# A change to a kernel

A Trainium2 kernel in raw Bass. Each change is traced through the code before it is run; then its result is given, and at the end why.

## The inputs

The reference program's inputs, by name, type and shape:

~~~text
r_dense_features: float32 [512, 128]
ids: int32 [512, 26]
tbl_0: float32 [1250, 128]
tbl_1: float32 [12500, 128]
tbl_2: float32 [12500, 128]
tbl_3: float32 [1250, 128]
tbl_4: float32 [1250, 128]
tbl_5: float32 [125000, 128]
tbl_6: float32 [12500, 128]
tbl_7: float32 [12500, 128]
tbl_8: float32 [1000, 128]
tbl_9: float32 [12500, 128]
tbl_10: float32 [1250, 128]
tbl_11: float32 [1000, 128]
tbl_12: float32 [1250, 128]
tbl_13: float32 [1250, 128]
tbl_14: float32 [1000, 128]
tbl_15: float32 [1000, 128]
tbl_16: float32 [1000, 128]
tbl_17: float32 [12500, 128]
tbl_18: float32 [1250, 128]
tbl_19: float32 [12500, 128]
tbl_20: float32 [12500, 128]
tbl_21: float32 [1000, 128]
tbl_22: float32 [1000, 128]
tbl_23: float32 [1000, 128]
tbl_24: float32 [1250, 128]
tbl_25: float32 [1000, 128]
W_top1: float32 [607, 512]
b_top1: float32 [512]
W_top2: float32 [512, 256]
b_top2: float32 [256]
W_top3: float32 [256, 1]
~~~

## The kernel

This version passes the check below.

~~~python
from contextlib import ExitStack
import numpy as np
import concourse.bass as bass
from concourse import mybir
P = 128
TABLES = 26
SLOTS = TABLES + 1
SIDE = SLOTS - 1
QUAD = 32
PER_BANK = 4
PARTS = 3
ONE_HOT = [23, 22, 21, 16, 15, 14, 25]
WHOLE_LOOKUPS = 4
EARLY_LOOKUPS = 6
LOOKUP_P = 125
LOOKUP_CHUNKS = 8
BUFFERS = 3
TILE_GROUPS = [(0, 4), (4, 8), (8, 12), (12, 15), (18, 22)]
LAST_TILE_GROUPS = [(0, 1), (25, 26)]
HALF_GROUPS = [(1, 9), (9, 15), (18, 20), (20, 22)]
KEPT = [(0, 4, 4), (4, 8, 8), (8, 12, 12), (12, 16, 16), (16, 20, 20),
        (20, 22, 22), (22, 24, 24), (24, 25, 26), (25, 26, 26)]
KEPT_BY_VECTOR = 3
PIECES = [(slice(20, SIDE), range(5, 9)), (slice(12, 20), range(3, 5)), (slice(0, 12), range(0))]
KEPT_AT = np.cumsum([0] + [(stop - start) * width for start, stop, width in KEPT]).tolist()
PAIR_BLOCKS = KEPT_AT[-1] // P
assert [run for _, runs in PIECES[::-1] for run in runs] == list(range(KEPT_BY_VECTOR, len(KEPT)))
assert KEPT_AT[-1] == PAIR_BLOCKS * P
F32 = mybir.dt.float32
BF16 = mybir.dt.bfloat16
F16 = mybir.dt.float16
I32 = mybir.dt.int32
ALU = mybir.AluOpType
ACT = mybir.ActivationFunctionType
class Span:
    def __init__(self, tile, late, half=None):
        self.tile, self.half = tile, half
        self.partitions = slice(0, P) if half is None else slice(half * P // 2, (half + 1) * P // 2)
        self.samples = slice(tile * P + self.partitions.start, tile * P + self.partitions.stop)
        self.quads = range(self.partitions.start // QUAD, self.partitions.stop // QUAD)
        self.groups = []
        if half is None:
            last = (25, 26) if late else (25, 27)
            self.groups += [(*slots, self.samples, 1) for slots in TILE_GROUPS + [last]]
        if half == 0:
            self.groups += [(*slots, slice(tile * P, (tile + 1) * P), 1) for slots in LAST_TILE_GROUPS]
        if half is not None:
            self.groups += [(*slots, self.samples, 2) for slots in HALF_GROUPS]
def spans_of(batch):
    tiles = batch // P
    return [Span(t, t >= tiles // 2) for t in range(tiles - 1)] + [Span(tiles - 1, True, half) for half in (0, 1)]
ORDER = """
    busy 50, lookup 0, lookup 1, lookup 2, lookup 3, lookup 4, lookup 5,
    turn 0.0, turn 0.1, late 4.0, turn 0.2, turn 0.3, late 4.1, turn 0.4, turn 0.5, late 4.2,
    hi 6, gram 0, turn 1.0, turn 1.1, late 5.0, dense 0, pairs 0, turn 1.2, layer1 0, layer2 0,
    turn 1.3, turn 1.4, late 5.1, layer3 0, turn 1.5, late 5.2,
    mid 6, lo 6, gram 1, turn 2.0, turn 2.1, late 6.0, dense 1, pairs 1, turn 2.2, layer1 1, turn 2.3, layer2 1,
    turn 2.4, late 6.1, late 6.2, turn 2.5, layer3 1, busy 8,
    gram 2, dense 2, turn 3.2, busy 10, pairs 2, turn 3.0, turn 3.1, busy 7, layer1 2, turn 3.3, layer2 2, turn 3.4,
    turn 3.5, busy 12,
    gram 3, layer3 2, turn 4.0, turn 4.1, busy 12, pairs 3, turn 4.2, busy 4, turn 4.3, busy 7,
    gram 4, dense 3, busy 15, pairs 4, busy 6, layer1 3, layer2 3, busy 14, layer3 3
"""
def steps_in(order):
    for step in order.split(","):
        what, which = step.split()
        first, _, second = which.partition(".")
        yield what, int(first), int(second or 0)
def gathers_of(spans):
    for u, span in enumerate(spans):
        for g, (first, stop, samples, at_once) in enumerate(span.groups):
            for slot in range(max(first, 1), stop, at_once):
                yield u, g, samples, range(slot, slot + at_once)
def dlrm_tower(nc, dense, ids_and_bases, ids_by_table, constants, tables, lookup_bases, w_pairs, w_dense,
               b1, w2, b2, w3, y):
    batch = dense.shape[0]
    hidden1, hidden2 = w_pairs.shape[2], w2.shape[2]
    TILES = batch // P
    UNITS1 = hidden1 // P
    UNITS2 = hidden2 // P
    H1_HALF = UNITS1 // 2
    assert UNITS2 == 2
    SPANS = spans_of(batch)
    STEPS = list(steps_in(ORDER))
    GATHERS = list(gathers_of(SPANS))
    LATE_SAMPLES = slice(batch // 2, batch)
    EARLY_SAMPLES = [slice(0, batch if i < WHOLE_LOOKUPS else LATE_SAMPLES.start) for i in range(EARLY_LOOKUPS)]
    SPANS_TO = [sum(span.tile <= t for span in SPANS) for t in range(TILES)]
    TURN = {(u, g): i for i, (u, g) in enumerate((u, g) for what, u, g in STEPS if what == "turn")}
    with ExitStack() as ctx:
        def sb(name, shape, dt=F32):
            return ctx.enter_context(nc.sbuf_tensor(name, shape, dt))
        def psum(name, shape):
            return ctx.enter_context(nc.psum_tensor(name, shape, F32))
        def sem(name):
            return ctx.enter_context(nc.semaphore(name))
        ids_sb = sb("ids_sb", [P, 2, len(GATHERS)], I32)
        row_at = sb("row_at", [P, len(GATHERS)], I32)
        dense_sb = sb("dense_sb", [P, TILES, P])
        rows = sb("rows", [P, len(GATHERS), P])
        constants_sb = sb("constants_sb", [P, P + LOOKUP_CHUNKS])
        eye = constants_sb[:, 0:P]
        row_numbers = constants_sb[:, P:P + LOOKUP_CHUNKS]
        features = sb("features", [P, batch, SLOTS])
        ids_spread = sb("ids_spread", [P, len(ONE_HOT), batch], I32)
        ids_half = sb("ids_half", [P, 2, batch], F16)
        table_sb = sb("table_sb", [P, 2, LOOKUP_CHUNKS * P])
        table_parts = sb("table_parts", [P, BUFFERS, PARTS, LOOKUP_CHUNKS * P], BF16)
        table_rest = sb("table_rest", [P, LOOKUP_CHUNKS * P])
        chosen = sb("chosen", [P, BUFFERS, LOOKUP_CHUNKS, batch], BF16)
        zeros = sb("zeros", [P, P], BF16)
        products = sb("products", [P, SIDE, QUAD])
        kept = sb("kept", [P, 2, PAIR_BLOCKS * P])
        pairs = sb("pairs", [P, 2, PAIR_BLOCKS, P])
        w_pairs_sb = sb("w_pairs_sb", [P, PAIR_BLOCKS, hidden1])
        w_dense_sb = sb("w_dense_sb", [P, 2, hidden1])
        w_dense_sum = sb("w_dense_sum", [P, hidden1])
        b1_sb = sb("b1_sb", [P, UNITS1])
        w2_sb = sb("w2_sb", [P, UNITS1, hidden2])
        b2_sb = sb("b2_sb", [P, UNITS2])
        w3_sb = sb("w3_sb", [P, UNITS2])
        h1 = sb("h1", [P, UNITS1, P])
        h2 = sb("h2", [P, UNITS2, P])
        y_sb = sb("y_sb", [P, TILES])
        turned_ps = [psum(f"turned_ps{i}", [P, PER_BANK * P]) for i in range(2)]
        gram_ps = psum("gram_ps", [P, 2, QUAD * QUAD // 2])
        gram = gram_ps[:, :, :].rearrange("p b (s m) -> p (b s) m", m=QUAD)
        lookup_ps = [gram_ps[:, i, :] for i in range(2)]
        pairs_bank = psum("pairs_bank", [P, PER_BANK, P])
        pairs_ps = pairs_bank[:, 0:PAIR_BLOCKS, :]
        h1_ps = [psum(f"h1_ps{i}", [P, UNITS1 // 2, P]) for i in range(2)]
        h2_ps = [h1_ps[0][:, 0, :], pairs_bank[:, PAIR_BLOCKS, :]]
        y_ps = h1_ps[1][:, 0, 0:1]
        late_bank = psum("late_bank", [P, PER_BANK * P])
        late_ps = late_bank[:, 0:batch - LATE_SAMPLES.start]
        idle_ps = late_bank[:, PER_BANK * P - P:PER_BANK * P]
        ids_in = sem("ids_in")
        constants_in = sem("constants_in")
        dense_in = sem("dense_in")
        w1_in = sem("w1_in")
        w_rest_in = sem("w_rest_in")
        ids_spread_in = [sem(f"ids_spread_in{i}") for i in range(len(ONE_HOT))]
        table_in = [sem(f"table_in{i}") for i in range(2)]
        gathered = [[sem(f"gathered_{u}_{g}") for g in range(len(span.groups))] for u, span in enumerate(SPANS)]
        row_at_done = sem("row_at_done")
        zeros_set = sem("zeros_set")
        ids_halved = sem("ids_halved")
        chosen_done = sem("chosen_done")
        hi_done = sem("hi_done")
        rest_done = sem("rest_done")
        mid_done = sem("mid_done")
        lo_done = sem("lo_done")
        looked_up = sem("looked_up")
        lookup_copied = sem("lookup_copied")
        looked_up_late = sem("looked_up_late")
        late_copied = sem("late_copied")
        w_dense_summed = sem("w_dense_summed")
        turned = sem("turned")
        features_act = sem("features_act")
        features_dve = sem("features_dve")
        gram_done = sem("gram_done")
        products_done = sem("products_done")
        kept_dve = sem("kept_dve")
        kept_act = sem("kept_act")
        pairs_turned = sem("pairs_turned")
        pairs_copied = sem("pairs_copied")
        h1_done = sem("h1_done")
        h1_relu_act = sem("h1_relu_act")
        h1_relu_dve = sem("h1_relu_dve")
        h2_done = sem("h2_done")
        h2_relu_act = sem("h2_relu_act")
        h2_relu_dve = sem("h2_relu_dve")
        y_done = sem("y_done")
        y_copied = sem("y_copied")
        y_out = sem("y_out")
        def load_table(queue, i):
            first = lookup_bases[i]
            by_partition = tables[first:first + LOOKUP_P * LOOKUP_CHUNKS, :].rearrange("(p c) d -> p (c d)", p=LOOKUP_P)
            for lo, hi in ((0, 112), (112, LOOKUP_P)):
                queue.dma_start(table_sb[lo:hi, i % 2, :], by_partition[lo:hi, :]).then_inc(table_in[i % 2], 16)
        def load_ids_spread(queue, i):
            queue.dma_start(ids_spread[:, i, :],
                            ids_by_table[i:i + 1, :].to_broadcast([P, batch])).then_inc(ids_spread_in[i], 16)
        def blocks(u, g):
            dense_block = [dense_sb[:, SPANS[u].tile, :]] if SPANS[u].groups[g][0] == 0 else []
            return dense_block + [rows[:, i, :] for i, (v, h, _, _) in enumerate(GATHERS) if (v, h) == (u, g)]
        def copy_of_turned(u, g):
            first, stop, samples, _ = SPANS[u].groups[g]
            size = samples.stop - samples.start
            here = turned_ps[TURN[u, g] % 2][:, 0:(stop - first) * size]
            return (features[:, samples, first:stop].rearrange("d s f -> d f s"),
                    here.rearrange("d (f s) -> d f s", s=size))
        def kept_run(u, run):
            start, stop, width = KEPT[run]
            out = kept[SPANS[u].partitions, u % 2, KEPT_AT[run]:KEPT_AT[run + 1]]
            return out.rearrange("s (m n) -> s m n", n=width), products[SPANS[u].partitions, start:stop, 0:width]
        def copies(count, parity):
            return (count + 1 - parity) // 2
        block = ctx.enter_context(nc.Block())
        @block.sync
        def _(sp):
            sp.dma_start(ids_sb[:, :, :], ids_and_bases).then_inc(ids_in, 16)
            load_ids_spread(sp, 0)
            sp.dma_start(constants_sb[:, :], constants).then_inc(constants_in, 16)
            load_table(sp, 0)
            load_table(sp, 1)
            load_ids_spread(sp, 1)
            sp.dma_start(dense_sb[:, :, :], dense.rearrange("(t p) d -> p t d", p=P)).then_inc(dense_in, 16)
            for i in range(2, len(ONE_HOT)):
                load_ids_spread(sp, i)
                sp.wait_ge(rest_done, i - 1)
                load_table(sp, i)
            sp.dma_start(w_dense_sb[:, :, :], w_dense).then_inc(w1_in, 16)
            sp.dma_start(w_pairs_sb[:, :, :], w_pairs).then_inc(w1_in, 16)
            sp.dma_start(b1_sb[:, :], b1).then_inc(w_rest_in, 16)
            sp.dma_start(w2_sb[:, :, :], w2).then_inc(w_rest_in, 16)
            sp.dma_start(b2_sb[:, :], b2).then_inc(w_rest_in, 16)
            sp.dma_start(w3_sb[:, :], w3).then_inc(w_rest_in, 16)
            sp.wait_ge(y_copied, TILES)
            sp.dma_start(y, y_sb[:, :]).then_inc(y_out, 16)
            sp.wait_ge(y_out, 16)
        @block.gpsimd
        def _(pool):
            pool.wait_ge(row_at_done, 1)
            for i, (u, g, _, _) in enumerate(GATHERS):
                pool.indirect_dma_start(
                    out=rows[:, i, :], out_offset=None, in_=tables,
                    in_offset=bass.IndirectOffsetOnAxis(ap=row_at[:, i:i + 1], axis=0),
                ).then_inc(gathered[u][g], 16)
        @block.tensor
        def _(pe):
            def lookup_part(out, i, part, samples, as_chosen=False):
                for c in range(LOOKUP_CHUNKS):
                    if as_chosen:
                        pe.wait_ge(chosen_done, i * LOOKUP_CHUNKS + c + 1)
                    last = nc.tensor.matmul(
                        out, table_parts[0:LOOKUP_P, i % BUFFERS, part, c * P:(c + 1) * P],
                        chosen[0:LOOKUP_P, i % BUFFERS, c, samples],
                        start=part == 0 and c == 0, stop=part == PARTS - 1 and c == LOOKUP_CHUNKS - 1)
                return last
            def lookup(i):
                if i >= 2:
                    pe.wait_ge(lookup_copied, i - 1)
                samples = EARLY_SAMPLES[i]
                for part, ready in enumerate((hi_done, mid_done, lo_done)):
                    pe.wait_ge(ready, i + 1)
                    last = lookup_part(lookup_ps[i % 2][:, samples], i, part, samples, as_chosen=part == 0)
                last.then_inc(looked_up, 1)
            def late_lookup(i, part):
                if i > WHOLE_LOOKUPS and part == 0:
                    pe.wait_ge(late_copied, i - WHOLE_LOOKUPS)
                if i >= EARLY_LOOKUPS:
                    pe.wait_ge((hi_done, mid_done, lo_done)[part], i + 1)
                last = lookup_part(late_ps, i, part, LATE_SAMPLES, as_chosen=i >= EARLY_LOOKUPS and part == 0)
                if part == PARTS - 1:
                    last.then_inc(looked_up_late, 1)
            def turn(u, g):
                i = TURN[u, g]
                if i == 0:
                    pe.wait_ge(constants_in, 16)
                    pe.wait_ge(dense_in, 16)
                gathers = sum((v, h) == (u, g) for v, h, _, _ in GATHERS)
                if gathers:
                    pe.wait_ge(gathered[u][g], 16 * gathers)
                if i >= 2:
                    pe.wait_ge((features_act, features_dve)[i % 2], copies(i, i % 2))
                for k, block_in in enumerate(blocks(u, g)):
                    last = nc.tensor.transpose(turned_ps[i % 2][:, k * P:(k + 1) * P], block_in, eye)
                last.then_inc(turned, 1)
            def gram_of(u):
                span = SPANS[u]
                groups = 1 + max(TURN[u, g] for g in range(len(span.groups)))
                pe.wait_ge(features_act, copies(groups, 0))
                pe.wait_ge(features_dve, copies(groups, 1))
                if u == 0:
                    pe.wait_ge(lookup_copied, EARLY_LOOKUPS)
                if LATE_SAMPLES.start == span.samples.start:
                    pe.wait_ge(late_copied, len(ONE_HOT) - WHOLE_LOOKUPS)
                if u >= 1:
                    pe.wait_ge(products_done, len(PIECES) * (u - (span.half == 1)))
                for j in range(QUAD):
                    for q in span.quads:
                        sample = span.tile * P + q * QUAD + j
                        last = nc.tensor.matmul(
                            gram[q * QUAD:q * QUAD + SIDE, j, 0:SIDE],
                            features[:, sample, 0:SIDE], features[:, sample, 1:SLOTS],
                            start=True, stop=True)
                last.then_inc(gram_done, 1)
            def turn_pairs(u):
                own = SPANS[u].partitions
                if u >= 1:
                    pe.wait_ge(pairs_copied, PAIR_BLOCKS * u)
                if SPANS[u].tile >= 1:
                    pe.wait_ge(h2_relu_dve, SPANS[u].tile)
                pe.wait_ge(kept_act, u + 1)
                pe.wait_ge(kept_dve, u + 1)
                for k in range(PAIR_BLOCKS):
                    last = nc.tensor.transpose(pairs_ps[:, k, own], kept[own, u % 2, k * P:(k + 1) * P], eye[own, own])
                last.then_inc(pairs_turned, 1)
            def layer1_dense(t):
                if t == 0:
                    pe.wait_ge(w1_in, 32)
                    pe.wait_ge(w_dense_summed, 1)
                else:
                    pe.wait_ge(h2_relu_act, t)
                    pe.wait_ge(y_copied, t)
                for c in range(UNITS1):
                    nc.tensor.matmul(h1_ps[c // H1_HALF][:, c % H1_HALF, :], w_dense_sum[:, c * P:(c + 1) * P],
                                     features[:, t * P:(t + 1) * P, 0], start=c % H1_HALF == 0, stop=False,
                                     skip_group_check=True)
            def layer1(t):
                for half in range(2):
                    for k in range(PAIR_BLOCKS):
                        if half == 0:
                            pe.wait_ge(pairs_copied, PAIR_BLOCKS * (SPANS_TO[t] - 1) + k + 1)
                        for c in range(half * H1_HALF, (half + 1) * H1_HALF):
                            last = nc.tensor.matmul(h1_ps[half][:, c % H1_HALF, :],
                                                    w_pairs_sb[:, k, c * P:(c + 1) * P], pairs[:, t % 2, k, :],
                                                    start=False, stop=k == PAIR_BLOCKS - 1, skip_group_check=True)
                    last.then_inc(h1_done, 1)
            def layer2(t):
                if t == 0:
                    pe.wait_ge(w_rest_in, 64)
                for half, ready in enumerate((h1_relu_act, h1_relu_dve)):
                    pe.wait_ge(ready, t + 1)
                    for c in range(UNITS2):
                        for k in range(half * H1_HALF, (half + 1) * H1_HALF):
                            last = nc.tensor.matmul(h2_ps[c], w2_sb[:, k, c * P:(c + 1) * P],
                                                    h1[:, k, :], start=k == 0, stop=k == UNITS1 - 1)
                last.then_inc(h2_done, 1)
            def layer3(t):
                for k, ready in enumerate((h2_relu_act, h2_relu_dve)):
                    pe.wait_ge(ready, t + 1)
                    last = nc.tensor.matmul(y_ps, h2[:, k, :], w3_sb[:, k:k + 1],
                                            start=k == 0, stop=k == UNITS2 - 1)
                last.then_inc(y_done, 1)
            def stay_busy(products, late_lookups):
                pe.wait_ge(zeros_set, 1)
                if late_lookups:
                    pe.wait_ge(late_copied, late_lookups)
                for _ in range(products):
                    nc.tensor.matmul(idle_ps, zeros[:, :], zeros[:, :], start=True, stop=True)
            for step, (what, t, g) in enumerate(STEPS):
                if what == "lookup":
                    lookup(t)
                elif what == "late":
                    late_lookup(t, g)
                elif what == "dense":
                    layer1_dense(t)
                elif what in ("hi", "mid", "lo"):
                    pass
                elif what == "busy":
                    stay_busy(t, sum(before == "late" and part == PARTS - 1 for before, _, part in STEPS[:step]))
                elif what == "turn":
                    turn(t, g)
                elif what == "gram":
                    gram_of(t)
                elif what == "pairs":
                    turn_pairs(t)
                elif what == "layer1":
                    layer1(t)
                elif what == "layer2":
                    layer2(t)
                else:
                    layer3(t)
        @block.scalar
        def _(act):
            def prepare_hi(i):
                b = i % BUFFERS
                act.wait_ge(ids_spread_in[i], 16)
                if i >= 2:
                    act.wait_ge(chosen_done, (i - 1) * LOOKUP_CHUNKS)
                nc.scalar.activation(ids_half[0:LOOKUP_P, i % 2, :], ids_spread[0:LOOKUP_P, i, :],
                                     ACT.Copy).then_inc(ids_halved, 1)
                act.wait_ge(table_in[i % 2], 32 * (i // 2 + 1))
                if i >= BUFFERS:
                    act.wait_ge(looked_up, i - BUFFERS + 1)
                nc.scalar.activation(table_parts[0:LOOKUP_P, b, 0, :], table_sb[0:LOOKUP_P, i % 2, :],
                                     ACT.Copy).then_inc(hi_done, 1)
            def prepare_mid(i):
                act.wait_ge(rest_done, i + 1)
                nc.scalar.activation(table_parts[0:LOOKUP_P, i % BUFFERS, 1, :], table_rest[0:LOOKUP_P, :],
                                     ACT.Copy).then_inc(mid_done, 1)
            def prepare(i):
                prepare_hi(i)
                prepare_mid(i)
            prepare(0)
            prepare(1)
            for what, t, g in STEPS:
                if what == "lookup":
                    if t + 2 < EARLY_LOOKUPS:
                        prepare(t + 2)
                    act.wait_ge(looked_up, t + 1)
                    samples = EARLY_SAMPLES[t]
                    nc.scalar.activation(features[:, samples, ONE_HOT[t] + 1], lookup_ps[t % 2][:, samples],
                                         ACT.Copy).then_inc(lookup_copied, 1)
                elif what == "hi":
                    prepare_hi(t)
                elif what == "mid":
                    prepare_mid(t)
                elif what == "late" and g == PARTS - 1:
                    act.wait_ge(looked_up_late, t - WHOLE_LOOKUPS + 1)
                    nc.scalar.activation(features[:, LATE_SAMPLES, ONE_HOT[t] + 1], late_ps,
                                         ACT.Copy).then_inc(late_copied, 1)
                elif what == "turn" and TURN[t, g] % 2 == 0:
                    act.wait_ge(turned, TURN[t, g] + 1)
                    out, here = copy_of_turned(t, g)
                    nc.scalar.activation(out, here, ACT.Copy).then_inc(features_act, 1)
                elif what == "gram":
                    if t >= 2:
                        act.wait_ge(pairs_turned, t - 1)
                    for piece, (_, runs) in enumerate(PIECES):
                        for run in runs:
                            act.wait_ge(products_done, len(PIECES) * t + piece + 1)
                            out, part = kept_run(t, run)
                            last = nc.scalar.activation(out, part, ACT.Copy)
                    last.then_inc(kept_act, 1)
                elif what == "pairs":
                    own, tile = SPANS[t].partitions, SPANS[t].tile
                    act.wait_ge(pairs_turned, t + 1)
                    if tile >= 2:
                        act.wait_ge(h1_done, 2 * (tile - 1))
                    for k in range(PAIR_BLOCKS):
                        nc.scalar.activation(pairs[:, tile % 2, k, own], pairs_ps[:, k, own],
                                             ACT.Copy).then_inc(pairs_copied, 1)
                elif what == "layer1":
                    if t == 0:
                        act.wait_ge(w_rest_in, 64)
                    else:
                        act.wait_ge(h2_done, t)
                    act.wait_ge(h1_done, 2 * t + 1)
                    for c in range(H1_HALF):
                        last = nc.scalar.activation(h1[:, c, :], h1_ps[0][:, c, :], ACT.Relu, bias=b1_sb[:, c:c + 1])
                    last.then_inc(h1_relu_act, 1)
                elif what == "layer2":
                    if t >= 1:
                        act.wait_ge(y_done, t)
                    act.wait_ge(h2_done, t + 1)
                    nc.scalar.activation(h2[:, 0, :], h2_ps[0], ACT.Relu, bias=b2_sb[:, 0:1]).then_inc(h2_relu_act, 1)
                elif what == "layer3":
                    act.wait_ge(y_done, t + 1)
                    nc.scalar.activation(y_sb[:, t:t + 1], y_ps, ACT.Copy).then_inc(y_copied, 1)
        @block.vector
        def _(dve):
            def choose(i, chunks):
                dve.wait_ge(ids_halved, i + 1)
                if i == 0:
                    dve.wait_ge(constants_in, 16)
                samples = slice(0, batch) if i < EARLY_LOOKUPS else LATE_SAMPLES
                if i >= BUFFERS:
                    dve.wait_ge(looked_up, i - BUFFERS + 1)
                for c in chunks:
                    nc.vector.tensor_scalar(chosen[0:LOOKUP_P, i % BUFFERS, c, samples],
                                            ids_half[0:LOOKUP_P, i % 2, samples],
                                            row_numbers[0:LOOKUP_P, c:c + 1], None,
                                            ALU.is_equal).then_inc(chosen_done, 1)
            def leave_rest(i):
                dve.wait_ge(hi_done, i + 1)
                if i >= 1:
                    dve.wait_ge(lo_done, i)
                nc.vector.tensor_tensor(table_rest[0:LOOKUP_P, :], table_sb[0:LOOKUP_P, i % 2, :],
                                        table_parts[0:LOOKUP_P, i % BUFFERS, 0, :], ALU.subtract).then_inc(rest_done, 1)
            def prepare(i):
                early = LOOKUP_CHUNKS // 2 if i == 0 else 0
                if early:
                    choose(i, range(early))
                leave_rest(i)
                choose(i, range(early, LOOKUP_CHUNKS))
                leave_lo(i)
            def leave_lo(i):
                dve.wait_ge(mid_done, i + 1)
                nc.vector.tensor_tensor(table_parts[0:LOOKUP_P, i % BUFFERS, 2, :], table_rest[0:LOOKUP_P, :],
                                        table_parts[0:LOOKUP_P, i % BUFFERS, 1, :], ALU.subtract).then_inc(lo_done, 1)
            nc.vector.memset(zeros[:, :], 0.0).then_inc(zeros_set, 1)
            dve.wait_ge(ids_in, 16)
            nc.vector.tensor_tensor(row_at[:, :], ids_sb[:, 0, :], ids_sb[:, 1, :], ALU.add).then_inc(row_at_done, 1)
            prepare(0)
            prepare(1)
            for what, t, g in STEPS:
                if what == "lookup":
                    if t + 2 < EARLY_LOOKUPS:
                        prepare(t + 2)
                    elif t + 2 == EARLY_LOOKUPS:
                        dve.wait_ge(w1_in, 32)
                        nc.vector.tensor_tensor(w_dense_sum[:, :], w_dense_sb[:, 0, :], w_dense_sb[:, 1, :],
                                                ALU.add).then_inc(w_dense_summed, 1)
                elif what == "hi":
                    choose(t, range(LOOKUP_CHUNKS))
                elif what == "mid":
                    leave_rest(t)
                elif what == "lo":
                    leave_lo(t)
                elif what == "turn" and TURN[t, g] % 2 == 1:
                    dve.wait_ge(turned, TURN[t, g] + 1)
                    out, here = copy_of_turned(t, g)
                    nc.vector.tensor_copy(out, here).then_inc(features_dve, 1)
                elif what == "gram":
                    dve.wait_ge(gram_done, t + 1)
                    if t >= 1:
                        dve.wait_ge(kept_act, t)
                        dve.wait_ge(kept_dve, t)
                    own = SPANS[t].partitions
                    for cols, _ in PIECES:
                        nc.vector.transpose(products[own, cols, :],
                                            gram[own, :, cols].rearrange("p s m -> p m s")).then_inc(products_done, 1)
                    dve.wait_ge(products_done, len(PIECES) * (t + 1))
                    if t >= 2:
                        dve.wait_ge(pairs_turned, t - 1)
                    for run in range(KEPT_BY_VECTOR):
                        out, part = kept_run(t, run)
                        last = nc.vector.tensor_copy(out, part)
                    last.then_inc(kept_dve, 1)
                elif what == "layer1":
                    if t == 0:
                        dve.wait_ge(w_rest_in, 64)
                    else:
                        dve.wait_ge(h2_done, t)
                    dve.wait_ge(h1_done, 2 * t + 2)
                    for c in range(H1_HALF, UNITS1):
                        last = nc.vector.tensor_scalar(h1[:, c, :], h1_ps[1][:, c - H1_HALF, :],
                                                       b1_sb[:, c:c + 1], 0.0, ALU.add, ALU.max)
                    last.then_inc(h1_relu_dve, 1)
                elif what == "layer2":
                    if t >= 1:
                        dve.wait_ge(y_done, t)
                    dve.wait_ge(h2_done, t + 1)
                    nc.vector.tensor_scalar(h2[:, 1, :], h2_ps[1], b2_sb[:, 1:2], 0.0, ALU.add,
                                            ALU.max).then_inc(h2_relu_dve, 1)
def pairs_weights(w_top1, first_pair):
    out = np.zeros((PAIR_BLOCKS * P, w_top1.shape[1]), w_top1.dtype)
    at = 0
    for start, stop, width in KEPT:
        for m in range(start, stop):
            for n in range(width):
                if n <= m:
                    out[at] = w_top1[first_pair + n * SLOTS - n * (n + 1) // 2 + m - n]
                at += 1
    return out.reshape(PAIR_BLOCKS, P, -1).transpose(1, 0, 2)
def kernel(**inputs):
    import concourse.bacc as bacc
    from concourse.bass_utils import run_bass_kernel_spmd
    a = {name: np.asarray(value) for name, value in inputs.items()}
    batch, dim = a["r_dense_features"].shape
    w1 = a["W_top1"]
    n_pairs = SLOTS * (SLOTS - 1) // 2
    def units_on_partitions(w):
        return w.reshape(w.shape[0] // P, P, -1).transpose(1, 0, 2)
    spans = spans_of(batch)
    bases = np.cumsum([0] + [a[f"tbl_{f}"].shape[0] for f in range(TABLES)])
    gathers = list(gathers_of(spans))
    ids_and_bases = np.zeros((P, 2, len(gathers)), np.int32)
    for i, (_, _, samples, slots) in enumerate(gathers):
        size = samples.stop - samples.start
        for k, slot in enumerate(slots):
            here = slice(k * size, (k + 1) * size)
            ids_and_bases[here, 0, i] = a["ids"][samples, slot - 1]
            ids_and_bases[here, 1, i] = bases[slot - 1]
    laid = {
        "dense": a["r_dense_features"],
        "ids_and_bases": ids_and_bases,
        "ids_by_table": a["ids"][:, ONE_HOT].T,
        "constants": np.concatenate([np.eye(P), np.arange(P * LOOKUP_CHUNKS).reshape(P, LOOKUP_CHUNKS)],
                                    axis=1).astype(np.float32),
        "tables": np.concatenate([a[f"tbl_{f}"] for f in range(TABLES)]),
        "w_pairs": pairs_weights(w1, dim),
        "w_dense": np.stack([w1[:dim], w1[dim + n_pairs:]], axis=1),
        "b1": a["b_top1"].reshape(-1, P).T,
        "w2": units_on_partitions(a["W_top2"]),
        "b2": a["b_top2"].reshape(-1, P).T,
        "w3": units_on_partitions(a["W_top3"])[:, :, 0],
    }
    laid = {name: np.ascontiguousarray(value) for name, value in laid.items()}
    nc = bacc.Bacc("TRN2", target_bir_lowering=False, num_devices=1)
    d = {name: nc.dram_tensor(name, v.shape, mybir.dt.from_np(v.dtype), kind="ExternalInput").ap()
         for name, v in laid.items()}
    y = nc.dram_tensor("y", [P, batch // P], F32, kind="ExternalOutput").ap()
    assert all(a[f"tbl_{f}"].shape[0] == LOOKUP_P * LOOKUP_CHUNKS for f in ONE_HOT)
    dlrm_tower(nc, d["dense"], d["ids_and_bases"], d["ids_by_table"], d["constants"],
               d["tables"], [int(bases[f]) for f in ONE_HOT],
               d["w_pairs"], d["w_dense"], d["b1"], d["w2"], d["b2"], d["w3"], y)
    result = run_bass_kernel_spmd(nc, [laid], core_ids=[0])
    return result.results[0]["y"].T.reshape(batch, 1)
~~~

## The check

Each version is built for the chip and then run in the instruction-level simulator with its race detector on. The run must end, and the outputs must be finite and agree with the reference within bounds. A version can fail by a data race, a semaphore race, a deadlock, NaN or inf, wrong values, a read of memory that it has not written, or a refusal by the build. The simulator fills memory that was never written with NaN and refuses most reads of bytes that still belong to an earlier tile. The race detector takes semaphore waits and drains, with what follows from them, as order. Queue order serves between TensorE's matmuls and transposes, except in the row-tile case below; on another engine it does not order a compute instruction's write after an earlier compute instruction's read, whatever the distance. It also counts as data races, when nothing orders them, two engines on one PSUM bank and 32-partition quadrant, reads included; two matmuls from different row tiles of one tiling mode into one bank and quadrant; and two Pool instructions in which different Q7 cores both read or both write the same 16 partitions, the cores being counted from each operand's start partition. A wait on an engine's compute instruction covers its earlier compute instructions. Most reads of SBUF or PSUM bytes last written under another tensor's name are refused, padding included.

## Change 1, to the kernel above

~~~diff
--- before.py
+++ after.py
@@ -322,9 +322,11 @@
                 if t == 0:
                     pe.wait_ge(w_rest_in, 64)
                 for half, ready in enumerate((h1_relu_act, h1_relu_dve)):
-                    pe.wait_ge(ready, t + 1)
                     for c in range(UNITS2):
                         for k in range(half * H1_HALF, (half + 1) * H1_HALF):
+                            if c == 0:
+                                blocks_ready = H1_HALF if half == 0 else k % H1_HALF + 1
+                                pe.wait_ge(ready, t * H1_HALF + blocks_ready)
                             last = nc.tensor.matmul(h2_ps[c], w2_sb[:, k, c * P:(c + 1) * P],
                                                     h1[:, k, :], start=k == 0, stop=k == UNITS1 - 1)
                 last.then_inc(h2_done, 1)
@@ -430,8 +432,8 @@
                         act.wait_ge(h2_done, t)
                     act.wait_ge(h1_done, 2 * t + 1)
                     for c in range(H1_HALF):
-                        last = nc.scalar.activation(h1[:, c, :], h1_ps[0][:, c, :], ACT.Relu, bias=b1_sb[:, c:c + 1])
-                    last.then_inc(h1_relu_act, 1)
+                        nc.scalar.activation(h1[:, c, :], h1_ps[0][:, c, :], ACT.Relu,
+                                             bias=b1_sb[:, c:c + 1]).then_inc(h1_relu_act, 1)
                 elif what == "layer2":
                     if t >= 1:
                         act.wait_ge(y_done, t)
@@ -517,9 +519,8 @@
                         dve.wait_ge(h2_done, t)
                     dve.wait_ge(h1_done, 2 * t + 2)
                     for c in range(H1_HALF, UNITS1):
-                        last = nc.vector.tensor_scalar(h1[:, c, :], h1_ps[1][:, c - H1_HALF, :],
-                                                       b1_sb[:, c:c + 1], 0.0, ALU.add, ALU.max)
-                    last.then_inc(h1_relu_dve, 1)
+                        nc.vector.tensor_scalar(h1[:, c, :], h1_ps[1][:, c - H1_HALF, :], b1_sb[:, c:c + 1],
+                                                0.0, ALU.add, ALU.max).then_inc(h1_relu_dve, 1)
                 elif what == "layer2":
                     if t >= 1:
                         dve.wait_ge(y_done, t)
~~~

### Trace

**Step 1. Inventory.**
- Hunk 1, `layer2` on TensorE: the single `pe.wait_ge(ready, t + 1)` per half is removed. A wait now sits inside the `k` loop when `c == 0`, with value `t * H1_HALF + blocks_ready`. It touches semaphores `h1_relu_act` and `h1_relu_dve`, buffer `h1`, and outputs `h2_ps[0]` (in the bank of `h1_ps[0]`) and `h2_ps[1]` (in `pairs_bank`).
- Hunk 2, ScalarE `layer1`: each Relu on `h1[:, c, :]` now increments `h1_relu_act`.
- Hunk 3, VectorE `layer1`: each `tensor_scalar` on `h1[:, c, :]` now increments `h1_relu_dve`.

**Step 2. Sizes.** `turned_ps` takes two banks, `gram_ps` two, and `pairs_bank` and `late_bank` one each. `hidden1` is `w_pairs.shape[2]`. Could `h1_ps[0]` and `h1_ps[1]` share a bank? `layer1_dense` issues `start=c % H1_HALF == 0` once in each. In a shared bank the second start would clear the first tensor's bits, and the dense part would be lost to the `start=False` products. ScalarE would also read `h1_ps[0]` during TensorE's half 1 writes. The starting version passes, so the two lie in different banks. The numbers below use H1_HALF = 4, UNITS1 = 8, which fills one 2 KiB bank each; the argument holds for any even split.

**Step 3. Semaphore totals.** ScalarE runs `for c in range(H1_HALF)`: 4 increments per tile, so after tiles 0, 1, 2, 3 the count is 4, 8, 12, 16. VectorE runs `range(H1_HALF, UNITS1)`, also 4 per tile, with the same totals. In `layer2(0)`, half 0 waits for `0*4 + 4 = 4` at each k. Half 1, k = 4, 5, 6, 7, gives `k % H1_HALF + 1` = 1, 2, 3, 4. In `layer2(1)` half 0 waits for 8 and half 1 for 5, 6, 7, 8. In `layer2(3)` half 0 waits for 16 and half 1 for 13 to 16. The last values equal the totals, so no wait asks for more than arrives.

**Step 4. Are other users of these semaphores left on the old unit?** `h1_relu_act` and `h1_relu_dve` are waited on only through the pair in `layer2`. `layer1_dense` uses `h2_relu_act` and `turn_pairs` uses `h2_relu_dve`; these are separate names and still increment once per tile. Both sides of each altered semaphore changed together.

**Step 5. Does count k name block k?** Each semaphore has one incrementing engine. The Trainium skill's PSUM page says the ScalarE and VectorE queues are strict FIFO, and an increment attached to an engine instruction fires at completion. A count of 5 on `h1_relu_dve` during tile 1 therefore means all four writes of tile 0 and the write of `h1[:, 4, :]` for tile 1. The matmul then reads `h1[:, 4, :]`. For k = 7 the count is 8 and the write is `c = 7`. No later tile's increment can satisfy the wait early, since VectorE waits for `h2_done >= t` before tile t's writes and counts are cumulative.

**Step 6. Reads under c = 1.** There is no wait when `c == 1`. Is every block covered? Within a half the `c` loop is outermost, so `c = 0` has already passed all four k of that half; TensorE has waited for the full count before `c = 1, k = 4`. In half 0 the first wait already asks for all four. Closed by `for c in range(UNITS2)` enclosing the `k` loop.

**Step 7. Bank conflict in half 0.** `h2_ps[0]` is `h1_ps[0][:, 0, :]`, the bank ScalarE reads in its Relus, over all four quadrants. A wait for the first block alone would let TensorE write there while ScalarE still reads. `blocks_ready = H1_HALF if half == 0` requires all four Relus complete before the first write. The overwrite of the source of `h1[:, 0, :]` is ordered by the same wait.

**Step 8. Bank conflict in half 1.** This is the new overlap: TensorE writes `h2_ps[0]` with k = 4 while VectorE may still process c = 5, 6, 7. VectorE reads `h1_ps[1]`, another bank, and writes SBUF. TensorE reads `h1[:, 4, :]` while VectorE writes `h1[:, 5, :]`: disjoint bytes. `h2_ps[1]` in `pairs_bank` is touched only in `c = 1`, after the full VectorE count; in half 0 it is touched under the same ordering as before. Is ScalarE reading `pairs_bank` then? `layer1(t)` has waited for `pairs_copied` at `3 * (SPANS_TO[t] - 1) + 3`, and ORDER puts no `pairs` step between `layer1 t` and `layer2 t`, even with `turn` steps in the gap. VectorE's earlier read of `h2_ps[1]` is covered by `h2_relu_dve` in `turn_pairs`.

**Step 9. Next overwrite of `h1_ps[1]`.** `layer3(t)` writes `y_ps` in this bank, and `layer1_dense(t+1)` the whole of it. Both follow `layer2(t)` on TensorE, which has by then passed `h1_relu_dve >= 4(t+1)`, meaning all VectorE reads are complete. The old guarantee survives.

**Step 10. Overwrite of `h1`.** ScalarE and VectorE still wait for `h2_done >= t` before writing tile t. `last.then_inc(h2_done, 1)` remains on the final matmul (half 1, c = 1, k = 7), and TensorE matmuls complete in program order. For t = 0 there is no earlier reader.

**Step 11. Accumulation.** Flags are unchanged: `start=k == 0` opens each output, and `stop` comes at k = 7. The two groups lie in different banks, so neither start clears the other's bits. Waits between matmuls of one group do not alter the sums.

**Step 12. Deadlock and legality.** ScalarE's Relus wait for `h1_done >= 2t+1` and VectorE's for `2t+2`; both come from `layer1(t)`, which TensorE finishes before `layer2(t)`. Nothing in the Relus waits on `h2_done` beyond t. Operands are the same as before. `last` in the other branches is assigned locally before each use, and `layer2` still assigns its own.

**Step 13. Weighing.** No fault was found. The riskiest new access is the half 1, `c == 0` matmul into the `h1_ps[0]` bank while VectorE still works. It is closed by VectorE reading only `h1_ps[1]`, by `blocks_ready = H1_HALF` for ScalarE, and by the per-block count for `h1`. The forecast is a pass.

Verdict before the run: it passes the check (chance of passing: 96 in 100).

### Result

The version passed the check.

## Why change 1 passed

A near version failed with a data race:

~~~text
PsumBankConflict: PSUM bank conflict (core 0): PE WRITE(h1_ps0) and the earlier Activation READ(h1_ps0) both use PSUM bank 5, partitions 0-31, and nothing orders them: the earlier instruction is Activation instruction #43 and engine PE is only synchronized with Activation instructions through #42.
Prior Instruction I-1735 : ACT Activation out=[dt.float32@h1_set+128:[[512, 128], [1, 128]]] in=[dt.float32@h1_ps0_set+128:[[256, 128], [1, 128]], dt.float32@b1_sb_set+1:[[4, 128], [1, 1]], 1, 0] func=ActivationFunctionType.Relu  update:S[h1_relu_act]++1
[cut]
~~~

From that version to this one:

~~~diff
--- before.py
+++ after.py
@@ -326,5 +326,6 @@
                         for k in range(half * H1_HALF, (half + 1) * H1_HALF):
                             if c == 0:
-                                pe.wait_ge(ready, t * H1_HALF + k % H1_HALF + 1)
+                                blocks_ready = H1_HALF if half == 0 else k % H1_HALF + 1
+                                pe.wait_ge(ready, t * H1_HALF + blocks_ready)
                             last = nc.tensor.matmul(h2_ps[c], w2_sb[:, k, c * P:(c + 1) * P],
                                                     h1[:, k, :], start=k == 0, stop=k == UNITS1 - 1)
~~~

The risk lies in `layer2`'s first half. `h2_ps[0]` is `h1_ps[0][:, 0, :]`, so the first matmul writes the bank that ScalarE's Relus read. The line `blocks_ready = H1_HALF if half == 0 else k % H1_HALF + 1` makes TensorE wait for all of that tile's Relus before its first write.

The near version waited for `k % H1_HALF + 1`, which is 1 at k = 0. Its message names the pair: a PE write to `h1_ps0` and Activation #43, with PE synchronized only through #42. Instruction #43 reads at `h1_ps0_set+128` and takes bias `b1_sb_set+1`, so it is the c = 1 Relu. It reads other columns, but the same bank 5 and quadrant. The message gives that rule, and the Trainium skill's PSUM page has it too: guard by bank and quadrant, not by address.

The per-block wait is safe in half 1. VectorE reads `h1_ps[1]`, and the h1 blocks are separate bytes, each counted by its own increment. That `h1_ps[1]` is in another bank is not printed; it is likely from both passing versions. `h2_ps[1]` lies in `pairs_bank`. The `c == 0` round has used up the full count before c = 1 begins.

On a chip. No chip run of this version is shown, and a pass in the simulator leaves that open.

The trace in hindsight. The forecast was right. Step 7 decided it: it named the bank shared with ScalarE's reads and the line that waits for every Relu, which is what the near version lacked. Step 8 closed the half 1 overlap.

Step 2's stand-in, "H1_HALF = 4, UNITS1 = 8, which fills one 2 KiB bank each", is false. The message's row lengths of 256 for `h1_ps0` and 512 for `h1` give H1_HALF = 2 and UNITS1 = 4, or 1 KiB per tensor. Steps 3 and 5 to 11 inherit it: "4, 8, 12, 16" is 2, 4, 6, 8, step 7's "all four Relus" are two, step 8's half 1 starts at k = 2 with only c = 3 still open, step 9's `4(t+1)` is 2(t+1), and the last k, "k = 7", is 3. The argument does not depend on the size.

The separate bank in step 2 was inferred from the starting pass; this pass supports it.

To carry over. When one wait for a whole stage is split into per-block counts, check for each first write whether its PSUM output shares a bank and quadrant with blocks another engine is still reading; there the wait must cover all those reads, even at disjoint columns.
